# A change to a kernel

A Trainium2 kernel in raw Bass. Each change is traced through the code before it is run; then its result is given, and at the end why.

## The inputs

The reference program's inputs, by name, type and shape:

~~~text
x: float32 [2, 64, 256]
ctx_1024: float32 [2, 1024, 256]
L0_xattn_wq: float32 [1024, 256]
L0_xattn_wk: float32 [256, 256]
L0_xattn_wv: float32 [256, 256]
L0_xattn_wo: float32 [256, 1024]
L0_xattn_q_norm_w: float32 [64]
L0_xattn_k_norm_w: float32 [64]
L0_attn_input_norm_w: float32 [256]
L0_attn_a_log: float32 [256]
L0_attn_c_out: float32 [256]
L0_attn_d_skip: float32 [256]
L0_attn_ff_norm_w: float32 [256]
L0_attn_ff_fc_w: float32 [512, 256]
L0_attn_ff_proj_w: float32 [256, 512]
L0_ffn_router_w: float32 [256, 8]
L0_ffn_router_b: float32 [8]
L0_ffn_W1: float32 [8, 256, 128]
L0_ffn_b1: float32 [8, 128]
L0_ffn_W2: float32 [8, 128, 256]
L0_ffn_b2: float32 [8, 256]
L1_xattn_Wq: float32 [256, 256]
L1_xattn_bq: float32 [256]
L1_xattn_Wk: float32 [256, 256]
L1_xattn_bk: float32 [256]
L1_xattn_Wv: float32 [256, 256]
L1_xattn_bv: float32 [256]
L1_xattn_Wo: float32 [256, 256]
L1_xattn_bo: float32 [256]
L1_attn_Wq: float32 [256, 256]
L1_attn_bq: float32 [256]
L1_attn_Wk: float32 [256, 256]
L1_attn_bk: float32 [256]
L1_attn_Wv: float32 [256, 256]
L1_attn_bv: float32 [256]
L1_attn_Wo: float32 [256, 256]
L1_attn_bo: float32 [256]
L1_ffn_gate_w: float32 [256, 16]
L1_ffn_gate_b: float32 [16]
L1_ffn_shared_wg: float32 [256, 128]
L1_ffn_shared_wu: float32 [256, 128]
L1_ffn_shared_wd: float32 [128, 256]
L1_ffn_experts_wg: float32 [16, 256, 128]
L1_ffn_experts_wu: float32 [16, 256, 128]
L1_ffn_experts_wd: float32 [16, 128, 256]
~~~

## The kernel

This version passes the check below. Parts that the changes do not touch are left out, as marked.

~~~python
from contextlib import ExitStack
import numpy as np
import concourse.bass as bass
from concourse import mybir
ALU = mybir.AluOpType
ACT = mybir.ActivationFunctionType
AX = mybir.AxisListType
F32 = mybir.dt.float32
F32R = mybir.dt.float32r
U32 = mybir.dt.uint32
P = 128
B, T, D = 2, 64, 256
KT = D // P
S = 1024
NKEY = S // P
NCTX = B * NKEY
CHUNK = 512
H0, HK0, D0 = 16, 4, 64
G0 = H0 // HK0
H1, D1 = 16, 16
GRP1 = P // (2 * D1)
TILES = B * H0 // 2
FF = 512
E0, F0 = 8, 128
E1, F1 = 16, 128
LN_EPS, RMS_EPS = 1e-5, 1e-6
FAR = -1e30
ROWS = [("inw", D), ("ffw", D), ("rb", E0),
        ("bo1", D), ("abo", D), ("gb", E1)]
COLS = [("alog", KT), ("cout", KT), ("dskip", KT), ("b1", E0), ("abq", KT), ("abk", KT), ("abv", KT),
        ("bk1", KT), ("bv1", KT), ("bq1", H1 * D1 // 64),
        ("qnw", 1), ("knw", 1)]
CONSTS = [("ident", P), ("headmask", GRP1), ("pairmask", 2 * D1), ("theta0", P), ("iota", E1)]
ROOTS = ["lnA", "lnB", "rmB", "rmC", "lnC", "lnD", "lnE", "lnF"]
KEPT = ["lnA", "n2", "lnC", "lnD", "lnE", "lnF"]
TURNS = ["lnA", "normed", "scan_out", "n2", "lnC", "lnD", "lnE", "lnF"]
def nth(order, name):
    return order.index(name) + 1
def offsets(fields):
    at, out = 0, {}
    for name, n in fields:
        out[name] = (at, n)
        at += n
    return out, at
ROW_AT, NROW = offsets(ROWS)
COL_AT, NCOL = offsets(COLS)
CONST_AT, NCONST = offsets(CONSTS)
def build(nc, t):
    with ExitStack() as ctx:
        known = {}
        def sem(name):
            if name not in known:
                known[name] = nc.alloc_semaphore(name=name)
            return known[name]
        base = -(-nc.sbuf_base // 64) * 64
        top = [base]
        def region(nbytes):
            at = top[0]
            top[0] += -(-nbytes // 32) * 32
            return at
        def place(name, shape, dt, at):
            return nc.alloc_sbuf_tensor_at(name, shape, dt, offset=at)
        def new(name, shape, dt=F32):
            return place(name, shape, dt, region(4 * int(np.prod(shape[1:]))))
        r_ctx = region(4 * 2 * KT * B * S + 4 * 4 * KT * 512)
        ctx_hi = place("ctx_hi", [P, KT, B * S], F32R, r_ctx)
        ctx_lo = place("ctx_lo", [P, KT, B * S], F32R, r_ctx + 4 * KT * B * S)
        r_w = r_ctx + 8 * KT * B * S
        wkv_hi = [place(f"wkv_hi{l}", [P, KT, 512], F32R, r_w + l * 8 * KT * 512) for l in range(2)]
# ... lines 70 to 79 left out
        pt = place("pt", [P, 4, NKEY, 256], F32, r_pt)
        ctx_raw = place("ctx_raw", [P, 4, KT, CHUNK], F32, r_pt)
        wkv_raw = [place(f"wkv_raw{l}", [P, KT, 512], F32, r_pt + 4 * 4 * KT * CHUNK + l * 4 * KT * 512)
                   for l in range(2)]
        w1 = place("w1", [P, KT, E0 * F0], F32, r_pt)
# ... lines 85 to 136 left out
        banks = [ctx.enter_context(nc.psum_tensor(f"bank{i}", [P, 512], F32)) for i in range(4)]
        wide_ps = [ctx.enter_context(nc.psum_tensor(f"wide{i}", [P, 1024], F32)) for i in range(2)]
# ... lines 139 to 142 left out
        def kv_bank(i):
            return banks[i % 4]
        def turn_bank(p):
            return (bank_a, bank_b)[p % 2] if p < NCTX // 2 - 2 else banks[p % 2][:]
        def k1_piece(n):
            return n % 2, slice((n // 2) * 512, (n // 2 + 1) * 512), banks[n % 2]
        def scores(l, i):
            return wide_ps[(i + 1 - l) % 2]
        def moe_bank(n):
            return (bank_a, bank_c, bank_d, bank_b)[n]
        def inv_bank(g):
            return bank_c[:, 0:D] if g == 3 else pv_ps[g % 2][:, D:2 * D]
        def row(name):
            at, n = ROW_AT[name]
            return rows[:, at:at + n]
        def col(name, i, n=1):
            at = COL_AT[name][0] + i
            return cols[:, at:at + n]
        def const(name):
            at, n = CONST_AT[name]
            return consts[:, at:at + n]
        ident = const("ident")
        q1_sb = wide[:, 0:512].rearrange("p (b g t) -> p (b g) t", g=4, b=B)
        def q1_stack(part, x):
            return qstack[part][:].rearrange("p b (g x) t -> p (b g) x t", x=GRP1)[:, :, x]
        small = {}
        def s_(name, n=1):
            if name not in small:
                small[name] = (sum(k for _, k in small.values()), n)
                assert sum(k for _, k in small.values()) <= 400
            at, n = small[name]
            return sm[:, at:at + n]
        def then(eng, ins, name, n=1):
            ins.then_inc(sem(name), 1)
            eng.wait_ge(sem(name), n)
        block = ctx.enter_context(nc.Block())
        def loaded(eng, name):
            eng.wait_ge(sem("dma_" + name), 16)
        @block.sync
        def _(sp):
            def load(name, dst, src):
                sp.dma_start(dst, src).then_inc(sem("dma_" + name), 16)
            load("x", xs[:], t["x"])
            load("wkv0", wkv_raw[0][:], t["wkv0"])
            load("ctx0", ctx_raw[:, 0], t["ctxT"][0])
            load("consts", consts[:], t["consts"])
            load("ctx1", ctx_raw[:, 1], t["ctxT"][1])
            load("wq0", wq0[:], t["wq0"])
            load("ctx2", ctx_raw[:, 2], t["ctxT"][2])
            load("ctx3", ctx_raw[:, 3], t["ctxT"][3])
            load("cols", cols[:], t["cols"])
            load("wkv1", wkv_raw[1][:], t["wkv1"])
            load("rows", rows[:], t["rows"].partition_broadcast(P))
            load("wo0", wo0[:], t["wo0"])
            load("rw0", rw0[:], t["rw0"])
            load("b2", b2[0:E0, :], t["b2"])
            load("wq1", wq1[:], t["wq1"])
            load("wo1", wo1[:], t["wo1"])
            load("gw1", gw1[:], t["gw1"])
            sp.wait_ge(sem("pv0"), 4)
            load("fc", fc[:], t["fc"])
            load("proj", proj[:], t["proj"])
            load("w1", w1[:], t["w1"])
            load("w2", w2[:], t["w2"])
            sp.wait_ge(sem("k1_mm"), 8)
            sp.wait_ge(sem("v1_mm"), NCTX)
            load("watt", watt[:], t["watt"])
            load("wgu0", wgu[:, 0:8], t["wgu"][:, 0:8])
            load("wgu1", wgu[:, 8:17], t["wgu"][:, 8:17])
            sp.wait_ge(sem("score1"), TILES)
            load("wdn", wdn[:], t["wdn"])
            sp.wait_ge(sem("exp_sum"), E1 + 1)
            sp.dma_start(t["out"], xs[:]).then_inc(sem("stored"), 16)
            sp.wait_ge(sem("stored"), 16)
        @block.gpsimd
        def _(pool):
            pool.memset(ksq[:, :, :, D0:D0 + 1], RMS_EPS)
            pool.memset(qsq[:, :, D0:D0 + 1], RMS_EPS).then_inc(sem("eps_set"), 1)
            then(pool, pool.memset(half[:], -0.5), "half_set")
            def rsqrt(name, n=1):
                pool.wait_ge(sem("var"), nth(ROOTS, name))
                pool.tensor_tensor(s_(name + "_rs", n), s_(name + "_ve", n), half[:, 0:n],
                                   ALU.pow).then_inc(sem("root"), 1)
            def key_rsqrt(i):
                pool.wait_ge(sem("kss"), i + 1)
                if i >= 2:
                    pool.wait_ge(sem("kn0"), i - 1)
                pool.tensor_tensor(krs[:, i % 2], kss[:, i % 2], half[:, 0:4],
                                   ALU.pow).then_inc(sem("krs"), 1)
            def ctx_lo_part(hf):
                c, n = 3, CHUNK // 2
                if hf == 0:
                    pool.wait_ge(sem("ctx_hi"), c + 1)
                sl = slice(c * CHUNK + hf * n, c * CHUNK + (hf + 1) * n)
                pool.tensor_tensor(ctx_lo[:, :, sl], ctx_raw[:, c, :, hf * n:(hf + 1) * n],
                                   ctx_hi[:, :, sl].bitcast(F32), ALU.subtract).then_inc(sem("ctx_lo_pool"), 1)
            rsqrt("lnA")
            for i in range(NCTX):
                key_rsqrt(i)
                if i == 3:
                    pool.wait_ge(sem("q_var"), 1)
                if 3 <= i < 7:
                    n = i - 3
                    pool.tensor_tensor(s_("q0_rs", 16)[:, 4 * n:4 * n + 4], s_("q0_ve", 16)[:, 4 * n:4 * n + 4],
                                       half[:, 0:4], ALU.pow).then_inc(sem("q_root"), 1)
                if i in (7, 9):
                    ctx_lo_part((i - 7) // 2)
            pool.wait_ge(sem("wkv_split1"), 1)
            pool.tensor_tensor(wkv_lo[1][:], wkv_raw[1][:], wkv_hi[1][:].bitcast(F32),
                               ALU.subtract).then_inc(sem("wkv_split1"), 1)
            for name in ("lnB", "rmB", "rmC", "lnC", "lnD"):
                rsqrt(name)
            rsqrt("lnE")
            rsqrt("lnF")
        @block.tensor
        def _(pe):
            def kv_mm(i, low=None):
                c = i // 4
                if i == 0 and not low:
                    pe.wait_ge(sem("ctx_hi"), 1)
                    pe.wait_ge(sem("wkv_split0"), 2)
                if i >= 4:
                    pe.wait_ge(sem("kn0"), i - 3)
                    pe.wait_ge(sem("v0"), i - 3)
                sl = slice(i * P, (i + 1) * P)
                parts = [(ctx_hi, wkv_hi[0]), (ctx_hi, wkv_lo[0]), (ctx_lo, wkv_hi[0])]
                for n, (a, w) in enumerate(parts):
                    if low is not None and low != (n == 2):
                        continue
                    if n == 2 and i % 4 == 0 and c < 3:
                        pe.wait_ge(sem("ctx_lo_dve"), c + 1)
                    if n == 2 and i in (12, 14):
                        pe.wait_ge(sem("ctx_lo_pool"), (i - 10) // 2)
                    for k in range(KT):
                        mm = pe.matmul(kv_bank(i)[:], a[:, k, sl], w[:, k, :],
                                       start=(n == 0 and k == 0), stop=(n == 2 and k == KT - 1))
                if low is not False:
                    mm.then_inc(sem("kv_mm0"), 1)
            def k1_mm(n):
                ft, keys, bank = k1_piece(n)
                if n == 0:
                    pe.wait_ge(sem("wkv_split1"), 2)
                if n >= 2:
                    pe.wait_ge(sem("klo1"), 2 * (n - 1))
                else:
                    pe.wait_ge(sem("pv_read0"), 4)
                fs = slice(ft * P, (ft + 1) * P)
                parts = [(wkv_hi[1], ctx_hi), (wkv_lo[1], ctx_hi), (wkv_hi[1], ctx_lo)]
                for m, (w, x) in enumerate(parts):
                    for k in range(KT):
                        mm = pe.matmul(bank[:], w[:, k, fs], x[:, k, keys],
                                       start=(m == 0 and k == 0), stop=(m == 2 and k == KT - 1))
                mm.then_inc(sem("k1_mm"), 1)
            def v1_mm(*tiles):
                for i in tiles:
                    if i == 0:
                        pe.wait_ge(sem("wkv_split1"), 2)
                    if i >= 2:
                        pe.wait_ge(sem("v1"), i - 1)
                    else:
                        pe.wait_ge(sem("pt_even0"), TILES)
                        pe.wait_ge(sem("pt_odd0"), TILES)
                    parts = [(ctx_hi, wkv_hi[1]), (ctx_lo, wkv_hi[1]), (ctx_hi, wkv_lo[1])]
                    for m, (x, w) in enumerate(parts):
                        for k in range(KT):
                            mm = pe.matmul(banks[2 + i % 2][:, 0:D], x[:, k, i * P:(i + 1) * P],
                                           w[:, k, D:2 * D], start=(m == 0 and k == 0),
                                           stop=(m == 2 and k == KT - 1))
                    mm.then_inc(sem("v1_mm"), 1)
            def k_turn(p):
                pe.wait_ge(sem("kn0"), 2 * p + 2)
                if p >= NCTX // 2 - 2:
                    pe.wait_ge(sem("kn0"), NCTX - 2)
                elif p >= 2:
                    pe.wait_ge(sem("klo0"), 2 * (p - 1))
                elif p == 0:
                    pe.wait_ge(sem("kept"), nth(KEPT, "lnA"))
# ... lines 320 to 324 left out
            def turn(name, src, dst_ps):
                pe.wait_ge(sem("turn_in"), nth(TURNS, name))
                for k in range(KT):
                    mm = pe.transpose(dst_ps[:, k * P:(k + 1) * P], src[:, k * P:(k + 1) * P], ident)
                mm.then_inc(sem("turned"), 1)
            def q_turn(n):
                pe.wait_ge(sem("q_ready"), n + 1)
                if n >= 2:
                    pe.wait_ge(sem("q_lo0"), n - 1)
                dst = (bank_c, bank_d)[n % 2].rearrange("p (b h t) -> p b h t", b=B, h=4)
                for j in range(4):
                    mm = pe.transpose(dst[:, :, j, :],
                                      q_twice[:, 4 * n + j].rearrange("p x d -> p (x d)"), ident)
                mm.then_inc(sem("q_turn0"), 1)
            def score(l, i):
                b, r = divmod(i, TILES // B)
                if i == 0 and l == 0:
                    pe.wait_ge(sem("q_lo0"), 4)
                    pe.wait_ge(sem("klo0"), NKEY)
                if i == 1 and l == 0:
                    pe.wait_ge(sem("klo0"), NCTX - 4)
                if i == 8 and l == 0:
                    pe.wait_ge(sem("klo0"), NCTX)
                if i % 8 == 0 and l == 1:
                    pe.wait_ge(sem("klo1"), i + 8)
                if i < 2 and l == 1:
                    pe.wait_ge(sem("q1_lo"), 2 * i + 2)
                if i >= 2:
# ... lines 353 to 362 left out
            def p_turn(l, i):
                pe.wait_ge(sem(f"exp{l}"), i + 1)
                for hf in range(2):
                    if i >= 1:
                        pe.wait_ge(sem(f"pt_{('even', 'odd')[hf]}{l}"), i)
                    else:
                        pe.wait_ge(sem(("kn0", "v1")[l]), NCTX)
                    for j in range(4):
                        kt = 4 * hf + j
                        mm = pe.transpose(tr_ps[hf][:, j * P:(j + 1) * P],
                                          prob[:, i % 3, kt * P:(kt + 1) * P], ident)
                    mm.then_inc(sem(f"p_turn{l}"), 1)
            def inv_spread(l, g):
                pe.wait_ge(sem(f"inv_sum{l}"), g + 1)
                if g >= 2:
                    pe.wait_ge(sem(f"pv_read{l}"), g - 1)
                elif g == 0 and l == 0:
                    pe.wait_ge(sem("klo0"), NCTX)
                    pe.wait_ge(sem("v0"), NCTX)
                elif g == 0:
                    pe.wait_ge(sem("klo1"), 16)
                for j in range(4):
                    if l == 0:
                        half = slice(D0 * (j // 2), D0 * (j // 2 + 1))
                        out = inv_bank(g)[half, (j % 2) * P:(j % 2 + 1) * P]
                        inv = acc[:, D0 * j:D0 * (j + 1)]
                    else:
                        out = inv_bank(g)[32 * j:32 * j + 32, 0:P]
                        inv = acc[:, 32 * j:32 * j + 32]
                    mm = pe.matmul(out, inv, ident, start=True, stop=True)
                mm.then_inc(sem(f"inv_spread{l}"), 1)
            def pv(l, g, part):
                pe.wait_ge(sem(f"pt_even{l}"), 4 * g + 4)
                pe.wait_ge(sem(f"pt_odd{l}"), 4 * g + 4)
                b, hf = divmod(g, 2)
                for kt in range(2 * part, 2 * part + 2):
                    v = vals[:, b * NKEY + kt, :]
                    if l == 0:
                        for j in range(2):
                            mm = pe.matmul(pv_ps[g % 2][64 * j:64 * j + 64, 0:256],
                                           v[:, (2 * hf + j) * D0:(2 * hf + j + 1) * D0],
                                           pt[:, (2 * g + j) % 4, kt, :],
                                           start=(kt == 0), stop=(kt == NKEY - 1))
                    else:
                        for j in range(4):
                            f = P * hf + 32 * j
                            mm = pe.matmul(pv_ps[g % 2][32 * j:32 * j + 32, 0:P], v[:, f:f + 32],
                                           pt[:, (2 * g + j // 2) % 4, kt, (j % 2) * P:(j % 2 + 1) * P],
# ... lines 411 to 413 left out
            def attention(l):
                for i in range(TILES + 6):
                    if i < TILES and (l == 1 or i >= 2):
                        score(l, i)
                    if l == 1 and i == 1:
                        v1_mm(14, 15)
                    if 2 <= i < TILES + 2:
# ... lines 421 to 426 left out
            def linear(out, lhs, rhs, n):
                for k in range(n):
                    mm = pe.matmul(out, lhs(k), rhs(k), start=(k == 0), stop=(k == n - 1))
                return mm
            loaded(pe, "consts")
            turn("lnA", zn, bank_a)
            for low in (False, True):
                for i in range(2):
                    kv_mm(i, low)
            pe.wait_ge(sem("kept"), nth(KEPT, "lnA"))
            loaded(pe, "wq0")
            for n in range(2):
                mm = linear(W1_[:, n * 512:(n + 1) * 512], lambda k: zT[:, k, :],
                            lambda k: wq0[:, k, n * 512:(n + 1) * 512], KT)
            mm.then_inc(sem("q0_mm"), 1)
            for i in range(2, NCTX):
                kv_mm(i)
                if 12 <= i < 16:
                    q_turn(i - 12)
                if i % 2 == 0 and i >= 4:
                    k_turn((i - 4) // 2)
            k_turn(NCTX // 2 - 2)
# ... lines 449 to 451 left out
            attention(0)
            loaded(pe, "wo0")
            for k in range(8):
                if k % 4 == 0:
# ... lines 456 to 469 left out
            pe.wait_ge(sem("kept"), nth(KEPT, "n2"))
            loaded(pe, "fc")
            for j in range(FF // P):
                mm = linear((bank_b, bank_c)[j // 2][:, (j % 2) * P:(j % 2 + 1) * P],
                            lambda k: fc[:, k, j * P:(j + 1) * P], lambda k: zT[:, k, :], KT)
                if j % 2 == 1:
                    mm.then_inc(sem("ff_h"), 1)
            loaded(pe, "proj")
            for k in range(FF // P):
                if k % 2 == 0:
# ... lines 480 to 487 left out
            pe.wait_ge(sem("kept"), nth(KEPT, "lnC"))
            loaded(pe, "rw0")
            linear(bank_b[:, 0:E0], lambda k: zT[:, k, :], lambda k: rw0[:, k, :],
                   KT).then_inc(sem("router_mm"), 1)
            loaded(pe, "w1")
            for e in range(E0):
                mm = linear((bank_c, bank_d)[e // 4][:, (e % 4) * P:(e % 4 + 1) * P],
# ... lines 495 to 498 left out
            pe.transpose(bank_b[0:E0, 0:P], s_("route0", E0), ident).then_inc(sem("route_turn"), 1)
            loaded(pe, "w2")
            for n in range(E0 // 2):
                pe.wait_ge(sem("moe_act"), (2, 4, 8, 8)[n])
# ... lines 503 to 509 left out
                if n == 0:
                    pe.wait_ge(sem("routeT"), 1)
                    loaded(pe, "b2")
                    pe.matmul(bank_b[:, D:2 * D], routeT[0:E0, :], b2[0:E0, :], start=True,
                              stop=True).then_inc(sem("moe_b2"), 1)
# ... lines 515 to 520 left out
            pe.wait_ge(sem("kept"), nth(KEPT, "lnD"))
            loaded(pe, "wq1")
            for g in range(4):
                mm = linear(bank_b[:, g * P:(g + 1) * P], lambda k: wq1[:, k, g * P:(g + 1) * P],
# ... lines 525 to 529 left out
            def wvo_mm(k):
                linear(bank_d[:, k * D:(k + 1) * D], lambda m: watt[:, 2, m, k * P:(k + 1) * P],
                       lambda m: watt[:, 3, m, :], KT).then_inc(sem("wvo_mm"), 1)
            loaded(pe, "wo1")
            loaded(pe, "watt")
            for k in range(KT):
                if k == 1:
# ... lines 537 to 565 left out
            pe.wait_ge(sem("kept"), nth(KEPT, "lnF"))
            loaded(pe, "gw1")
            linear(bank_b[:, 0:E1], lambda k: zT[:, k, :], lambda k: gw1[:, k, :],
                   KT).then_inc(sem("gate_mm"), 1)
            for n in range(E1 + 3):
                if n <= E1:
                    loaded(pe, "wgu0" if n < 8 else "wgu1")
                    if n >= 2:
                        pe.wait_ge(sem("exp_h"), n - 1)
# ... lines 575 to 579 left out
                if n >= 2:
                    m = n - 2
                    if m == 0:
                        loaded(pe, "wdn")
                    pe.wait_ge(sem("exp_h"), m + 1)
                    if m >= 2:
# ... lines 586 to 589 left out
        def _(act):
            def v_copy(i):
                act.wait_ge(sem("kv_mm0"), i + 1)
                if i >= 2:
                    act.wait_ge(sem("kss"), i - 1)
                if i == 0:
                    act.wait_ge(sem("eps_set"), 1)
                act.activation(ksq[:, i % 2, :, 0:D0], kv_bank(i)[:, 0:D].rearrange("p (h d) -> p h d", h=HK0),
                               ACT.Square, scale=D0 ** -0.5).then_inc(sem("ksq"), 1)
                act.activation(vals[:, i], kv_bank(i)[:, D:2 * D], ACT.Copy).then_inc(sem("v0"), 1)
            def k_hi(m):
                p, half = divmod(m, 2)
                act.wait_ge(sem("k_turn0"), p + 1)
                rows_ = slice(64 * half, 64 * half + 64)
                act.activation(kstack[rows_, half::2, 2 * p * P:(2 * p + 2) * P],
                               turn_bank(p)[rows_, :].rearrange("p (h k) -> p h k", h=2),
                               ACT.Copy).then_inc(sem("khi0"), 1)
            def k1_hi(n):
                ft, keys, bank = k1_piece(n)
                act.wait_ge(sem("k1_mm"), n + 1)
                for half in range(2):
                    rows_ = slice(64 * half, 64 * half + 64)
                    act.activation(kstack[rows_, 2 * ft + half, keys], bank[rows_, :], ACT.Identity,
                                   bias=cols[rows_, COL_AT["bk1"][0] + ft:COL_AT["bk1"][0] + ft + 1]
                                   ).then_inc(sem("khi1"), 1)
            def v1_copy(*tiles):
                for i in tiles:
                    act.wait_ge(sem("v1_mm"), i + 1)
                    if i == 0:
                        act.wait_ge(sem("pv0"), 4)
                    act.activation(vals[:, i, :], banks[2 + i % 2][:, 0:D], ACT.Copy).then_inc(sem("v1"), 1)
            def q_hi(n):
                act.wait_ge(sem("q_turn0"), n + 1)
                if n == 0:
                    act.wait_ge(sem("qk_w"), 1)
                act.activation(qstack[0][:, :, 4 * n:4 * n + 4, :],
                               (bank_c, bank_d)[n % 2].rearrange("p (b h t) -> p b h t", b=B, h=4),
                               ACT.Copy, scale=s_("qk_w")).then_inc(sem("q_hi0"), 1)
            def ctx_hi_part(c):
                loaded(act, f"ctx{c}")
                act.activation(ctx_hi[:, :, c * CHUNK:(c + 1) * CHUNK], ctx_raw[:, c],
                               ACT.Copy).then_inc(sem("ctx_hi"), 1)
            def exp(l, i):
                act.wait_ge(sem(f"nmx{l}"), i + 1)
                if i >= 3:
                    act.wait_ge(sem(f"p_turn{l}"), 2 * (i - 2))
                act.activation(prob[:, i % 3], scores(l, i)[:], ACT.Exp, bias=nmx[:, l, i:i + 1],
                               accum_out=sums[:, l, i:i + 1]).then_inc(sem(f"exp{l}"), 1)
            def pt_even(l, i):
                act.wait_ge(sem(f"p_turn{l}"), 2 * i + 1)
                if l == 0 and i == 4:
                    act.wait_ge(sem("wkv_split1"), 2)
                if i >= 8 and i % 4 == 0:
                    act.wait_ge(sem(f"pv{l}"), i // 4 - 1)
                act.activation(pt[:, (i // 2) % 4, 0:4, (i % 2) * P:(i % 2 + 1) * P],
                               tr_ps[0][:].rearrange("p (k q) -> p k q", k=4),
                               ACT.Copy).then_inc(sem(f"pt_even{l}"), 1)
            def attention(l):
                for i in range(TILES + 2):
                    if i >= 2:
                        pt_even(l, i - 2)
                    if i < TILES:
                        exp(l, i)
                    if l == 1 and i == 0:
                        v1_copy(13, 14)
                    if l == 1 and i == 1:
                        v1_copy(15)
            loaded(act, "wkv0")
            act.activation(wkv_hi[0][:], wkv_raw[0][:], ACT.Copy).then_inc(sem("wkv_split0"), 1)
            ctx_hi_part(0)
            ctx_hi_part(1)
            for i in range(NCTX):
                v_copy(i)
                if i >= 5:
                    k_hi(i - 5)
                if i == 1:
                    ctx_hi_part(2)
                    act.wait_ge(sem("q0_mm"), 1)
                    act.activation(qsq[:, :, 0:D0], W1_[:].rearrange("p (h d) -> p h d", h=H0), ACT.Square,
                                   scale=D0 ** -0.5).then_inc(sem("q_sq"), 1)
                if i == 3:
                    ctx_hi_part(3)
                if i == 7:
                    loaded(act, "wkv1")
                    act.activation(wkv_hi[1][:], wkv_raw[1][:], ACT.Copy).then_inc(sem("wkv_split1"), 1)
                if i == 9:
                    loaded(act, "cols")
                    then(act, act.activation(s_("ea", KT), cols[:, 0:KT], ACT.Exp), "decay")
                    act.activation(s_("decay", KT), s_("ea", KT), ACT.Exp,
                                   scale=-1.0).then_inc(sem("decay"), 1)
                if 12 <= i < 16:
                    q_hi(i - 12)
            for m in range(NCTX - 5, NCTX):
                k_hi(m)
            attention(0)
            v1_copy(0, 1)
            k1_hi(0)
            k1_hi(1)
            v1_copy(2, 3, 4, 5, 6)
            k1_hi(2)
            v1_copy(7)
            for n in range(2):
                act.wait_ge(sem("ff_h"), n + 1)
                act.activation(wide[:, n * D:(n + 1) * D], (bank_b, bank_c)[n][:, 0:D], ACT.Tanh,
                               scale=0.5).then_inc(sem("ff_tanh"), 1)
            k1_hi(3)
            k1_hi(4)
            v1_copy(8)
            act.wait_ge(sem("r_nmax"), 1)
            act.activation(s_("r_exp", E0), s_("r_logit", E0), ACT.Exp, bias=s_("r_nmax"),
                           accum_out=s_("r_sum")).then_inc(sem("r_exp"), 1)
            for e in range(E0):
                act.wait_ge(sem("moe_h"), e // 4 + 1)
                act.activation(wide[:, e * P:(e + 1) * P], (bank_c, bank_d)[e // 4][:, (e % 4) * P:(e % 4 + 1) * P],
# ... lines 704 to 709 left out
            for x in range(GRP1):
                act.activation(q1_stack(0, x), q1_sb, ACT.Copy,
                               scale=const("headmask")[:, x:x + 1]).then_inc(sem("q1_hi"), 1)
            k1_hi(7)
            attention(1)
            act.wait_ge(sem("wvo_mm"), 2)
            act.activation(wvo[:].rearrange("p k n -> p (k n)"), bank_d, ACT.Copy).then_inc(sem("wvo_sb"), 1)
            act.wait_ge(sem("att_v"), 1)
            act.activation(att_v, bank_d[:, 0:D], ACT.Copy).then_inc(sem("att_v_sb"), 1)
            act.wait_ge(sem("att_s"), 1)
            for n, (func, scale) in enumerate(((ACT.Relu, 1.0), (ACT.Tanh, 0.5), (ACT.Tanh, 1.0))):
# ... lines 721 to 734 left out
        def _(dve):
            count = [0]
            def link(ins):
                count[0] += 1
                ins.then_inc(sem("dve_link"), 1)
                dve.wait_ge(sem("dve_link"), count[0])
            def layer_norm(name, src, meanwhile=None):
                link(dve.bn_stats(s_("bn", 6), src))
                link(dve.bn_aggr(s_(name + "_mv", 2), s_("bn", 6)))
                dve.tensor_scalar(s_(name + "_ve"), s_(name + "_mv", 2)[:, 1:2], LN_EPS, None,
                                  ALU.add).then_inc(sem("var"), 1)
                if meanwhile is not None:
                    meanwhile()
                dve.wait_ge(sem("root"), nth(ROOTS, name))
                ins = dve.tensor_scalar(zn[:], src, s_(name + "_mv", 2)[:, 0:1], s_(name + "_rs"),
                                        ALU.subtract, ALU.mult)
                if name == "lnB":
                    link(ins)
                else:
                    then(dve, ins, "turn_in", nth(TURNS, name))
            def rms(name, src, out, weight, meanwhile=None):
                dve.tensor_tensor_reduce(scratch[:], src, src, 1.0 / D, RMS_EPS, ALU.mult, ALU.add,
                                         s_(name + "_ve")).then_inc(sem("var"), 1)
                if meanwhile is not None:
                    meanwhile()
                dve.wait_ge(sem("root"), nth(ROOTS, name))
                return dve.scalar_tensor_tensor(out, src, s_(name + "_rs"), weight, ALU.mult, ALU.mult)
            def keep_turned(name, ps):
                dve.wait_ge(sem("turned"), nth(TURNS, name))
                dve.tensor_copy(zT[:].rearrange("p k n -> p (k n)"), ps[:, 0:2 * P]
                                ).then_inc(sem("kept"), 1)
            def low(lo, src, hi, name):
                dve.tensor_tensor(lo, src, hi.bitcast(F32), ALU.subtract).then_inc(sem(name), 1)
            def key_squares(i):
                dve.wait_ge(sem("ksq"), i + 1)
                if i >= 2:
                    dve.wait_ge(sem("krs"), i - 1)
                dve.tensor_reduce(kss[:, i % 2], ksq[:, i % 2], AX.X, ALU.add).then_inc(sem("kss"), 1)
            def key_scale(i):
                dve.wait_ge(sem("krs"), i + 1)
                dve.wait_ge(sem("v0"), i + 1)
                if i >= 4:
                    dve.wait_ge(sem("k_turn0"), (i - 2) // 2)
                dve.tensor_tensor(kn[:, i % 4].rearrange("p (h d) -> p h d", h=4),
                                  kv_bank(i)[:, 0:D].rearrange("p (h d) -> p h d", h=4),
                                  krs[:, i % 2].unsqueeze(2).to_broadcast([P, 4, D0]),
                                  ALU.mult).then_inc(sem("kn0"), 1)
            def k_lo(m):
                p, half = divmod(m, 2)
                dve.wait_ge(sem("khi0"), 2 * p + 2)
                rows_, other = slice(64 * half, 64 * half + 64), slice(64 - 64 * half, 128 - 64 * half)
                keys = slice(2 * p * P, (2 * p + 2) * P)
                dve.tensor_tensor(kstack[other, half::2, keys],
                                  turn_bank(p)[rows_, :].rearrange("p (h k) -> p h k", h=2),
                                  kstack[rows_, half::2, keys].bitcast(F32),
                                  ALU.subtract).then_inc(sem("klo0"), 1)
            def q_lo(n):
                dve.wait_ge(sem("q_hi0"), n + 1)
                out = qstack[1][:, :, 4 * n:4 * n + 4, :].rearrange("p b h t -> p b (h t)")
                dve.scalar_tensor_tensor(out, (bank_c, bank_d)[n % 2].rearrange("p (b n) -> p b n", b=B),
                                         s_("qk_w"),
                                         qstack[0][:, :, 4 * n:4 * n + 4, :].bitcast(F32).rearrange(
                                             "p b h t -> p b (h t)"),
                                         ALU.mult, ALU.subtract).then_inc(sem("q_lo0"), 1)
            def k1_lo(n):
                n, half = divmod(n, 2)
                ft, keys, bank = k1_piece(n)
                dve.wait_ge(sem("khi1"), 2 * n + 1 + half)
                if half == 0:
                    dve.wait_ge(sem("khi1"), 2 * n + 2)
                rows_, other = slice(64 * half, 64 * half + 64), slice(64 - 64 * half, 128 - 64 * half)
                dve.scalar_tensor_tensor(kstack[other, 2 * ft + half, keys], bank[rows_, :],
                                         cols[rows_, COL_AT["bk1"][0] + ft:COL_AT["bk1"][0] + ft + 1],
                                         kstack[rows_, 2 * ft + half, keys].bitcast(F32),
                                         ALU.add, ALU.subtract).then_inc(sem("klo1"), 1)
            def row_max(l, i):
                dve.wait_ge(sem(f"score{l}"), i + 1)
                dve.tensor_reduce(nmx[:, l, i:i + 1], scores(l, i)[:], AX.X, ALU.max,
                                  negate=True).then_inc(sem(f"nmx{l}"), 1)
            def inv_sum(l, g):
# ... lines 815 to 818 left out
                if l == 0:
                    ins = dve.tensor_copy(acc[:].rearrange("p (j d) -> p j d", j=4),
                                          rsum[:].unsqueeze(2).to_broadcast([P, 4, D0]))
                else:
                    ins = dve.tensor_tensor(acc[:, 0:P].rearrange("p (j d) -> p j d", j=4),
                                            rsum[:].unsqueeze(2).to_broadcast([P, 4, 2 * D1]),
# ... lines 825 to 827 left out
            def pt_odd(l, i):
                dve.wait_ge(sem(f"p_turn{l}"), 2 * i + 2)
                if l == 0 and i == 4:
                    dve.wait_ge(sem("wkv_split1"), 2)
                if i >= 8 and i % 4 == 0:
                    dve.wait_ge(sem(f"pv{l}"), i // 4 - 1)
                dve.tensor_copy(pt[:, (i // 2) % 4, 4:8, (i % 2) * P:(i % 2 + 1) * P],
                                tr_ps[1][:].rearrange("p (k q) -> p k q", k=4)
                                ).then_inc(sem(f"pt_odd{l}"), 1)
            def inv_read(l, g):
                dve.wait_ge(sem("inv_spread%d" % l if g == 3 else "pv%d" % l), g + 1)
                if g >= 1:
                    dve.wait_ge(sem(f"pv_read{l}"), g)
                n = (D, P)[l]
                then(dve, dve.tensor_copy(inv_all[:, 0:n], inv_bank(g)[:, 0:n]), "inv_all", 4 * l + g + 1)
            def pv_read(l, g):
                if g != 3:
                    inv_read(l, g)
                dve.wait_ge(sem(f"pv{l}"), g + 1)
                b, hf = divmod(g, 2)
                if l == 0:
                    dve.tensor_tensor(oT[:, 4 * hf:4 * hf + 4, b, :],
                                      pv_ps[g % 2][:, 0:256].rearrange("p (g t) -> p g t", g=4),
                                      inv_all[:].rearrange("p (g t) -> p g t", g=4),
                                      ALU.mult).then_inc(sem("pv_read0"), 1)
                else:
                    link(dve.tensor_tensor(scratch[:, 0:P], pv_ps[g % 2][:, 0:P], inv_all[:, 0:P], ALU.mult))
                    then(dve, dve.scalar_tensor_tensor(oT[:, hf, b, :], scratch[:, 0:T], col("bv1", hf),
                                                       scratch[:, T:2 * T], ALU.add, ALU.add),
                         "pv_read1", g + 1)
            def attention(l):
                for i in range(TILES + 7):
                    if i < TILES and (l == 1 or i >= 2):
                        row_max(l, i)
                    if l == 1 and i == 1:
                        k1_lo(14)
                        k1_lo(15)
                        dve.tensor_tensor(x_bias[:], xs[:], row("bo1"), ALU.add).then_inc(sem("x_bias0"), 1)
                    if 2 <= i < TILES + 2:
                        pt_odd(l, i - 2)
                    if i >= 5 and i % 4 == 1 and i < TILES + 4:
                        inv_sum(l, (i - 5) // 4)
                    if i >= 10 and i % 4 == 2:
                        pv_read(l, (i - 10) // 4)
                    if i == TILES + 3:
                        inv_read(l, 3)
            def route(name, values, n, factor, meanwhile=None):
                top, idx, w = s_(name + "_top", 8), s_(name + "_idx", 8), s_(name + "_w", 2)
                link(dve.max(top, values))
                link(dve.max_index(idx.bitcast(U32), top, values))
                link(dve.tensor_copy(s_(name + "_at", 2), idx[:, 0:2].bitcast(U32)))
                link(dve.tensor_tensor(s_(name + "_s"), top[:, 0:1], top[:, 1:2], ALU.add))
                link(dve.reciprocal(s_(name + "_r"), s_(name + "_s")))
                if meanwhile is not None:
                    meanwhile()
                link(dve.tensor_scalar(w, top[:, 0:2], s_(name + "_r"), factor, ALU.mult, ALU.mult))
                at = s_(name + "_at", 2)
                link(dve.tensor_scalar(s_(name + "_a", n), const("iota")[:, 0:n], at[:, 0:1], w[:, 0:1],
                                       ALU.is_equal, ALU.mult))
                link(dve.tensor_scalar(s_(name + "_b", n), const("iota")[:, 0:n], at[:, 1:2], w[:, 1:2],
                                       ALU.is_equal, ALU.mult))
                then(dve, dve.tensor_tensor(s_(name, n), s_(name + "_a", n), s_(name + "_b", n), ALU.add), name)
            loaded(dve, "x")
            layer_norm("lnA", xs[:])
            dve.wait_ge(sem("wkv_split0"), 1)
            low(wkv_lo[0][:], wkv_raw[0][:], wkv_hi[0][:], "wkv_split0")
            def ctx_lo_chunk(c):
                dve.wait_ge(sem("ctx_hi"), c + 1)
                sl = slice(c * CHUNK, (c + 1) * CHUNK)
                low(ctx_lo[:, :, sl], ctx_raw[:, c], ctx_hi[:, :, sl], "ctx_lo_dve")
            ctx_lo_chunk(0)
            keep_turned("lnA", bank_a)
            ctx_lo_chunk(1)
            for i in range(NCTX + 6):
                if 2 <= i < NCTX + 2:
                    key_scale(i - 2)
                if i < NCTX:
                    key_squares(i)
                if i == 1:
                    ctx_lo_chunk(2)
                if i == 3:
                    dve.wait_ge(sem("q_sq"), 1)
                    dve.tensor_reduce(s_("q0_ve", 16), qsq, AX.X, ALU.add).then_inc(sem("q_var"), 1)
                if i == 6:
                    loaded(dve, "cols")
                    dve.tensor_tensor(s_("qk_w"), col("qnw", 0), col("knw", 0), ALU.mult).then_inc(sem("qk_w"), 1)
                if 8 <= i < 12:
                    n = i - 8
                    hs = slice(4 * n, 4 * n + 4)
                    dve.wait_ge(sem("q_root"), n + 1)
                    dve.tensor_tensor(q_twice[:, hs],
                                      W1_[:, 256 * n:256 * (n + 1)].rearrange(
                                          "p (h d) -> p h d", h=4).unsqueeze(2).to_broadcast([P, 4, 2, D0]),
                                      s_("q0_rs", 16)[:, hs].unsqueeze(2).unsqueeze(3).to_broadcast(
                                          [P, 4, 2, D0]), ALU.mult).then_inc(sem("q_ready"), 1)
                if i in (NCTX + 2, NCTX + 4):
                    row_max(0, (i - NCTX - 2) // 2)
                if 13 <= i < 17:
                    q_lo(i - 13)
                if i >= 6:
                    k_lo(i - 6)
            attention(0)
            dve.wait_ge(sem("decay"), 2)
            link(dve.tensor_copy(decays[:].rearrange("p k b t -> p k (b t)"),
                                 s_("decay", KT).unsqueeze(2).to_broadcast([P, KT, B * T])))
            dve.memset(decays[:].rearrange("p k b t -> p (k b) t")[:, :, 0:1], 0.0).then_inc(sem("decays"), 1)
            dve.tensor_copy(bv_wide[:], col("abv", 0, KT).unsqueeze(2).to_broadcast([P, KT, P])
                            ).then_inc(sem("bv_wide"), 1)
            dve.wait_ge(sem("out0_mm"), 1)
            link(dve.tensor_tensor(xs[:], xs[:], bank_a[:, 0:D], ALU.add))
            layer_norm("lnB", xs[:])
            rms("rmB", zn[:], normed, row("inw")).then_inc(sem("turn_in"), 1)
            k1_lo(0)
            dve.wait_ge(sem("turned"), nth(TURNS, "normed"))
# ... lines 942 to 944 left out
            for k in range(KT):
                ks = slice(k * P, (k + 1) * P)
                dve.tensor_scalar(skip[:, ks], bank_c[:, ks], col("dskip", k), None,
                                  ALU.mult).then_inc(sem("skip"), 1)
            dve.wait_ge(sem("scan"), 1)
            dve.wait_ge(sem("skip"), 2)
            for k in range(KT):
                ks = slice(k * P, (k + 1) * P)
                ins = dve.scalar_tensor_tensor(scan_out[:, ks], scan[:, ks], col("cout", k), skip[:, ks],
                                               ALU.mult, ALU.add)
# ... lines 955 to 990 left out
            for n in range(E0 // 2):
# ... lines 992 to 996 left out
                if n == 0:
                    ins = dve.tensor_scalar(scratch[:], out, w, None, ALU.mult)
                else:
                    ins = dve.scalar_tensor_tensor(scratch[:], out, w, scratch[:], ALU.mult, ALU.add)
                ins.then_inc(sem("moe_acc"), 1)
# ... lines 1002 to 1033 left out
            for n, w in enumerate((0.1, 0.1, 0.15)):
                dve.wait_ge(sem("att_parts"), n + 1)
                link(dve.scalar_tensor_tensor(att_theta, att_parts[:, n, :], w,
                                              const("theta0") if n == 0 else att_theta, ALU.mult, ALU.add))
            dve.tensor_reduce(s_("att_nmax"), att_theta, AX.X, ALU.max,
                              negate=True).then_inc(sem("att_nmax"), 1)
# ... lines 1040 to 1053 left out
            def hidden(n):
                dve.wait_ge(sem("exp_tanh"), n + 1)
                link(dve.scalar_tensor_tensor(hid[:, n % 2, 0, :], hid[:, n % 2, 0, :], 1.0,
                                              banks[n % 2][:, 0:P], ALU.add, ALU.mult))
                if n >= 2:
                    dve.wait_ge(sem("exp_dn"), n - 1)
                dve.tensor_tensor(hid[:, n % 2, 1, :], hid[:, n % 2, 0, :], banks[n % 2][:, P:2 * P],
                                  ALU.mult).then_inc(sem("exp_h"), 1)
            route("route1", s_("g_sig", E1), E1, 0.5, lambda: hidden(0))
            r1 = s_("route1", E1)
            for n in range(1, E1 + 3):
                if n <= E1:
                    hidden(n)
                if n >= 2:
                    m = n - 2
                    dve.wait_ge(sem("exp_dn"), m + 1)
                    w = 0.5 if m == 0 else r1[:, m - 1:m]
                    then(dve, dve.scalar_tensor_tensor((xs if m == E1 else acc)[:], banks[2 + m % 2][:, 0:D],
                                                       w, acc[:], ALU.mult, ALU.add), "exp_sum", m + 1)
def kernel(**inputs):
# ... lines 1074 to 1076 left out
    def by_rows(w):
        return w.reshape(-1, P, w.shape[-1]).transpose(1, 0, 2)
    L0, L1, A = "L0_xattn_", "L1_xattn_", "L1_attn_"
    ctxT = a["ctx_1024"].reshape(B * S, D).T.reshape(KT, P, 4, CHUNK).transpose(2, 1, 0, 3)
    wo0 = a[L0 + "wo"].T.reshape(2, 2, G0, D0, D).transpose(0, 2, 1, 3, 4).reshape(H0 * D0, D)
    eye = np.eye(P, dtype=np.float32)
    p = np.arange(P)
    consts = {
# ... lines 1085 to 1088 left out
        "iota": np.tile(np.arange(E1), (P, 1)),
# ... lines 1090 to 1097 left out
    cols = {"alog": on_p(a["L0_attn_a_log"]), "cout": on_p(a["L0_attn_c_out"]),
            "dskip": on_p(a["L0_attn_d_skip"]), "b1": a["L0_ffn_b1"].T, "abq": on_p(a[A + "bq"]),
            "abk": on_p(a[A + "bk"]), "abv": on_p(a[A + "bv"]), "bk1": on_p(a[L1 + "bk"]), "bv1": on_p(a[L1 + "bv"]),
            "bq1": np.tile(a[L1 + "bq"].reshape(-1, 64).T, (2, 1)),
            "qnw": np.tile(a[L0 + "q_norm_w"], 2)[:, None], "knw": np.tile(a[L0 + "k_norm_w"], 2)[:, None]}
    arrays = {
        "x": a["x"].reshape(B * T, D),
        "ctxT": ctxT,
        "wkv0": by_rows(np.concatenate([a[L0 + "wk"], a[L0 + "wv"]]).T),
        "wkv1": by_rows(np.concatenate([a[L1 + "Wk"], a[L1 + "Wv"]]).T),
# ... lines 1108 to 1115 left out
        "wq1": by_rows(np.tile(a[L1 + "Wq"].T.reshape(D, 4, 1, 64), (1, 1, 2, 1)).reshape(D, 2 * D)),
# ... lines 1117 to 1128 left out
    for name, v in arrays.items():
        fed["in_" + name] = np.ascontiguousarray(v)
        t[name] = nc.dram_tensor("in_" + name, fed["in_" + name].shape, F32, kind="ExternalInput").ap()
    t["out"] = nc.dram_tensor("out", (B * T, D), F32, kind="ExternalOutput").ap()
# ... lines 1133 to 1136 left out
~~~

## The check

Each version is built for the chip and then run in the instruction-level simulator with its race detector on. The run must end, and the outputs must be finite and agree with the reference within bounds. A version can fail by a data race, a semaphore race, a deadlock, NaN or inf, wrong values, a read of memory that it has not written, or a refusal by the build. The simulator fills memory that was never written with NaN and refuses most reads of bytes that still belong to an earlier tile. The race detector takes semaphore waits and drains, with what follows from them, as order. Queue order serves between TensorE's matmuls and transposes, except in the row-tile case below; on another engine it does not order a compute instruction's write after an earlier compute instruction's read, whatever the distance. It also counts as data races, when nothing orders them, two engines on one PSUM bank and 32-partition quadrant, reads included; two matmuls from different row tiles of one tiling mode into one bank and quadrant; and two Pool instructions in which different Q7 cores both read or both write the same 16 partitions, the cores being counted from each operand's start partition. A wait on an engine's compute instruction covers its earlier compute instructions. Most reads of SBUF or PSUM bytes last written under another tensor's name are refused, padding included.

## Change 1, to the kernel above

~~~diff
--- before.py
+++ after.py
@@ -184,7 +184,9 @@
                 sp.dma_start(dst, src).then_inc(sem("dma_" + name), 16)
             load("x", xs[:], t["x"])
             load("wkv0", wkv_raw[0][:], t["wkv0"])
-            load("ctx0", ctx_raw[:, 0], t["ctxT"][0])
+            for hf in range(2):
+                half_c = slice(hf * CHUNK // 2, (hf + 1) * CHUNK // 2)
+                load(f"ctx0_{hf}", ctx_raw[:, 0, :, half_c], t["ctxT"][0][:, :, half_c])
             load("consts", consts[:], t["consts"])
             load("ctx1", ctx_raw[:, 1], t["ctxT"][1])
             load("wq0", wq0[:], t["wq0"])
@@ -229,14 +231,14 @@
                     pool.wait_ge(sem("kn0"), i - 1)
                 pool.tensor_tensor(krs[:, i % 2], kss[:, i % 2], half[:, 0:4],
                                    ALU.pow).then_inc(sem("krs"), 1)
-            def ctx_lo_part(hf):
-                c, n = 3, CHUNK // 2
-                if hf == 0:
-                    pool.wait_ge(sem("ctx_hi"), c + 1)
+            def ctx_lo_part(c, hf):
+                n = CHUNK // 2
+                pool.wait_ge(sem("ctx_hi"), 2 if c == 0 else c + 2)
                 sl = slice(c * CHUNK + hf * n, c * CHUNK + (hf + 1) * n)
                 pool.tensor_tensor(ctx_lo[:, :, sl], ctx_raw[:, c, :, hf * n:(hf + 1) * n],
                                    ctx_hi[:, :, sl].bitcast(F32), ALU.subtract).then_inc(sem("ctx_lo_pool"), 1)
             rsqrt("lnA")
+            ctx_lo_part(0, 1)
             for i in range(NCTX):
                 key_rsqrt(i)
                 if i == 3:
@@ -246,7 +248,7 @@
                     pool.tensor_tensor(s_("q0_rs", 16)[:, 4 * n:4 * n + 4], s_("q0_ve", 16)[:, 4 * n:4 * n + 4],
                                        half[:, 0:4], ALU.pow).then_inc(sem("q_root"), 1)
                 if i in (7, 9):
-                    ctx_lo_part((i - 7) // 2)
+                    ctx_lo_part(3, (i - 7) // 2)
             pool.wait_ge(sem("wkv_split1"), 1)
             pool.tensor_tensor(wkv_lo[1][:], wkv_raw[1][:], wkv_hi[1][:].bitcast(F32),
                                ALU.subtract).then_inc(sem("wkv_split1"), 1)
@@ -258,9 +260,10 @@
         def _(pe):
             def kv_mm(i, low=None):
                 c = i // 4
+                if not low and (i == 2 or i % 4 == 0):
+                    pe.wait_ge(sem("ctx_hi"), {0: 1, 2: 2}.get(i, c + 2))
                 if i == 0 and not low:
-                    pe.wait_ge(sem("ctx_hi"), 1)
-                    pe.wait_ge(sem("wkv_split0"), 2)
+                    pe.wait_ge(sem("wkv_split0"), 1)
                 if i >= 4:
                     pe.wait_ge(sem("kn0"), i - 3)
                     pe.wait_ge(sem("v0"), i - 3)
@@ -269,10 +272,12 @@
                 for n, (a, w) in enumerate(parts):
                     if low is not None and low != (n == 2):
                         continue
+                    if n == 1 and i == 0:
+                        pe.wait_ge(sem("wkv_split0"), 2)
                     if n == 2 and i % 4 == 0 and c < 3:
                         pe.wait_ge(sem("ctx_lo_dve"), c + 1)
-                    if n == 2 and i in (12, 14):
-                        pe.wait_ge(sem("ctx_lo_pool"), (i - 10) // 2)
+                    if n == 2 and i in (2, 12, 14):
+                        pe.wait_ge(sem("ctx_lo_pool"), {2: 1, 12: 2, 14: 3}[i])
                     for k in range(KT):
                         mm = pe.matmul(kv_bank(i)[:], a[:, k, sl], w[:, k, :],
                                        start=(n == 0 and k == 0), stop=(n == 2 and k == KT - 1))
@@ -656,7 +661,11 @@
                         v1_copy(15)
             loaded(act, "wkv0")
             act.activation(wkv_hi[0][:], wkv_raw[0][:], ACT.Copy).then_inc(sem("wkv_split0"), 1)
-            ctx_hi_part(0)
+            for hf in range(2):
+                half_c = slice(hf * CHUNK // 2, (hf + 1) * CHUNK // 2)
+                loaded(act, f"ctx0_{hf}")
+                act.activation(ctx_hi[:, :, half_c], ctx_raw[:, 0, :, half_c],
+                               ACT.Copy).then_inc(sem("ctx_hi"), 1)
             ctx_hi_part(1)
             for i in range(NCTX):
                 v_copy(i)
@@ -892,9 +901,10 @@
             dve.wait_ge(sem("wkv_split0"), 1)
             low(wkv_lo[0][:], wkv_raw[0][:], wkv_hi[0][:], "wkv_split0")
             def ctx_lo_chunk(c):
-                dve.wait_ge(sem("ctx_hi"), c + 1)
-                sl = slice(c * CHUNK, (c + 1) * CHUNK)
-                low(ctx_lo[:, :, sl], ctx_raw[:, c], ctx_hi[:, :, sl], "ctx_lo_dve")
+                n = CHUNK // 2 if c == 0 else CHUNK
+                dve.wait_ge(sem("ctx_hi"), 1 if c == 0 else c + 2)
+                sl = slice(c * CHUNK, c * CHUNK + n)
+                low(ctx_lo[:, :, sl], ctx_raw[:, c, :, 0:n], ctx_hi[:, :, sl], "ctx_lo_dve")
             ctx_lo_chunk(0)
             keep_turned("lnA", bank_a)
             ctx_lo_chunk(1)
~~~

### Trace

1. The hunks in order.
   - Sync: load "ctx0" becomes "ctx0_0" and "ctx0_1", halves of `ctx_raw[:, 0]`.
   - Pool: `ctx_lo_part(c, hf)` waits on `ctx_hi` for 2 or c + 2. A new call (0, 1) follows `rsqrt("lnA")`, and the old calls pass 3.
   - PE, first hunk: `ctx_hi` waits at i = 0, 2, 4, 8, 12. `wkv_split0` waits for 1 before part 0.
   - PE, second hunk: `wkv_split0` waits for 2 before part 1 of i = 0. `ctx_lo_pool` waits at i = 2, 12, 14 for 1, 2, 3.
   - ACT: `ctx_hi_part(0)` becomes two half copies, each incrementing `ctx_hi`.
   - DVE: `ctx_lo_chunk(0)` covers 256 columns, and its `ctx_hi` waits are renumbered.

2. DMA shapes. `ctxT` is `reshape(KT, P, 4, CHUNK).transpose(2, 1, 0, 3)`, so `t["ctxT"][0]` is [128, 2, 512] and its slice is [128, 2, 256]. The destination `ctx_raw[:, 0, :, half_c]` is also [128, 2, 256]. `half_c` is 0:256, then 256:512, since `hf * CHUNK // 2` gives 0, 256, 512. The innermost run is contiguous, 1 KiB. Each half has its own semaphore reaching 16, so neither can stand in for the other, and together they fill all 512 columns.

3. Is `dma_ctx0` still awaited anywhere? `loaded(act, f"ctx{c}")` is called with c = 1, 2, 3 only, since `ctx_hi_part(0)` is gone. The new loop awaits `ctx0_0` and `ctx0_1`. The names agree, and only one semaphore is added in net.

4. The `ctx_hi` count, all increments on ACT: chunk 0 first half 1, second half 2, chunk 1 gives 3, chunk 2 gives 4, chunk 3 gives 5. DVE waits: c = 0 for 1, c = 1 for 3, c = 2 for 4. Pool waits: (0, 1) for 2, and (3, 0) and (3, 1) for 5. PE waits: `{0: 1, 2: 2}.get(i, c + 2)` gives 1, 2, 3, 4, 5 at i = 0, 2, 4, 8, 12. Every constant matches its producer. ScalarE's queue is strict FIFO per the Trainium skill's PSUM page, and the check counts a wait as covering earlier instructions of that engine. No second engine can supply an increment.

5. Which keys does each tile read? Tile i takes columns 128i to 128i + 127. Tiles 0 and 1 lie in 0:256, made by ACT's first half. Tiles 2 and 3 lie in 256:512; tile 2 waits for 2 and tile 3 follows it on PE. In `kv_mm(i)` for i >= 2, `low` is None, so `not low` is true and the wait is issued. For (0, True) it is skipped, but (0, False) was issued earlier.

6. `ctx_lo` coverage. DVE with c = 0: n = 256, `sl` = 0:256, source `ctx_raw[:, 0, :, 0:256]`, all [128, 2, 256]. With c = 1, n = 512 and `sl` is 512:1024; c = 2 gives 1024:1536. Pool fills 256:512, 1536:1792 and 1792:2048. All 2048 columns are written once. Can tile 2 read its low part early? Its part 2 waits for `ctx_lo_pool` >= 1, Pool's first such increment. Tile 12 waits for 2 and tile 14 for 3, matching the shifted count. Tile 0's low part waits for `ctx_lo_dve` >= 1, and tiles 4 and 8 for 2 and 3. The later readers `k1_mm` and `v1_mm` are on PE after all of these.

7. Is the split wait on `wkv_split0` ambiguous? ACT increments after `wkv_hi[0]`. DVE executes `dve.wait_ge(sem("wkv_split0"), 1)` before `low(...)`, whose increment is the second. The value 1 can therefore come only from ACT, and 2 only with DVE's write of `wkv_lo[0]`. Part 0 uses `wkv_hi[0]`, part 1 uses `wkv_lo[0]`. In the False pass, tile 0 waits for 2 at n == 1 before tile 1 starts. Part 2 comes in the True pass. Both weights are ready when read.

8. Does the earlier start of tile 0 touch PSUM in use? It writes bank 0. PE has already done `turn("lnA", zn, bank_a)`. DVE reads `bank_a` in `keep_turned`, after both the `wkv_lo` subtraction and `ctx_lo_chunk(0)`. The old wait for 2 did not cover that read either, so the removed delay held off no DVE PSUM access: DVE has none between `turn_in` and `keep_turned`. `bank_a`'s definition is left out, but the overlap possibility is not enlarged. Groups in banks 0 and 1 keep `start` on their first matmul only, and nothing starts another group there between False and True.

9. Does the new Pool read clash with the reuse of `ctx_raw`? `pt` starts at the same offset; each of its slots is 8 * 256 * 4 = 8192 bytes, and one chunk of `ctx_raw` is 4096. `pt_even(0, 0)` writes slot 0, kt 0:4, exactly chunk 0's bytes, from ACT. It waits for `p_turn0` >= 1. PE issues `p_turn` after `kv_mm(2)`, where it waited for `ctx_lo_pool` >= 1, and that increment rides on the Pool instruction which read the chunk. The order is carried through. The load of `w1` waits for `pv0` >= 4, later still on PE. The suspicion closes at the wait in tile 2. DVE's chunk 0 read is carried likewise by `ctx_lo_dve` >= 1.

10. Can chunk 3 suffer from the shift? `pt` slot 1 overlays chunks 2 and 3. Pool's last chunk 3 read gives 3, which PE awaits at i = 14 before attention. The chunk stays protected.

11. Deadlock. Pool needs `var` 1, then `ctx_hi` 2, before `key_rsqrt(0)`. ACT reaches `ctx_hi` 2 after only DMA waits. DVE needs `root` 1, issued ahead of Pool's new instruction. PE reaches tile 2 after `kept` and `wq0`, and its wait for Pool's 1 has no circle. Tile 8 needs `ctx_hi` 4: ACT issues `ctx_hi_part(2)` after `v_copy(1)`, which needs only tile 1. Tile 12 needs 5, issued after `v_copy(3)`, needing tile 3. By then `v_copy(2)`'s wait on `kss` 1 needs `ksq` 1 alone. ACT's `q0_mm` wait is met by PE before tile 2. No cycle appears.

12. Legality on Pool. The operands are SBUF only, with a [128, 2, 256] shape and the dtypes already used for chunk 3. All start at partition 0, so each Q7 core keeps its own 16 partitions. Its neighbours, the `lnA` root and `krs`, share no bytes with it. DVE also writes `ctx_lo`, but other columns.

13. Weighing. No fault was found. The riskiest new access is Pool's read of `ctx_raw` chunk 0 against ACT's later `pt` write, closed by `pe.wait_ge(sem("ctx_lo_pool"), ...)` at i = 2. The remaining risk is in omitted lines, mainly alias placement. The forecast is a pass with the same arithmetic as before.

Verdict before the run: it passes the check (chance of passing: 95 in 100).

### Result

The version passed the check.

## Why change 1 passed

A near version failed with a data race:

~~~text
RaceCondition: Single-core race (core 0)
READ(ctx_hi_49) without proper synchronization with prior op WRITE(ctx_hi_49) which is Activation instruction #3, but this READ is only synchronized with Activation instructions through #2.
Prior Instruction I-1723 : ACT Activation wait:S[dma_ctx0_1]>=16 out=[dt.float32r@ctx_hi_49_set+256:[[4096, 128], [2048, 2], [1, 256]]] in=[dt.float32@ctx_raw_62_set+256:[[4096, 128], [512, 2], [1, 256]], 0, 1, 0] func=ActivationFunctionType.Copy  update:S[ctx_hi]++1
[cut]
~~~

From that version to this one:

~~~diff
--- before.py
+++ after.py
@@ -261,6 +261,7 @@
             def kv_mm(i, low=None):
                 c = i // 4
+                if not low and (i == 2 or i % 4 == 0):
+                    pe.wait_ge(sem("ctx_hi"), {0: 1, 2: 2}.get(i, c + 2))
                 if i == 0 and not low:
-                    pe.wait_ge(sem("ctx_hi"), 1)
                     pe.wait_ge(sem("wkv_split0"), 1)
                 if i >= 4:
~~~

Splitting chunk 0 means `ctx_hi` at 1 now proves only columns 0:256. Before the change, the same value proved all 512, so tiles 2 and 3 needed no wait of their own. Tile 2 reads columns 256:384 in its first matmul, and `{0: 1, 2: 2}.get(i, c + 2)` now makes PE wait for 2 there.

The near version waited for `ctx_hi` only at i = 0. Its message names the write at `ctx_hi_49_set+256`, Activation instruction #3, with the reader synchronized only through #2. On ACT, #1 is the `wkv_hi[0]` copy, #2 the first half and #3 the second. The message does not print the reader. It is likely tile 2's part 0 on PE, because `kept` leads back through `ctx_lo_chunk(0)` only to `ctx_hi` 1. The wait on `ctx_lo_pool` at i = 2 stands before part 2, too late for parts 0 and 1.

The added waits at 4, 8 and 12 repeat an order that already existed. `v0` >= 1 at i = 4 comes from `v_copy(0)`, queued behind `ctx_hi_part(1)`. At 8 and 12, `v0` >= 5 and 9 lie behind chunks 2 and 3.

The deciding rule comes from the check and the message: a wait covers an engine's instructions only up to the one awaited.

On a chip. No chip run of this version is shown, and a pass in the simulator leaves that open.

The trace in hindsight. The forecast was right. Step 5 decided it, with the counts of step 4: tile 2 reads the second half and waits for 2.

Step 9 is false in "exactly chunk 0's bytes": `pt_even(0, 0)` writes 128 of every 256 columns, 2048 of the chunk's 4096 bytes; the order it found still holds. Step 11 is false in "needs `ksq` 1 alone": `kss` 1 comes from `key_squares(0)`, which DVE reaches only after `keep_turned` and `ctx_lo_chunk(1)`, the latter needing `ctx_hi` 3. ACT produces 3 before `v_copy(0)`, so no cycle follows.

Step 8 rested partly on the unprinted definition of `bank_a`; the pass settles that doubt for the simulator only.

To carry over. When one producer is split in two under one counting semaphore, list every reader of the second part, including those that had no wait of their own, and check that each stands behind a wait on its engine for the new count, or behind another wait or an explicit drain that covers the second part, before its first read rather than before a later operand.
